# Forming the gated output in the x ring and adding x back with accumulating DMAs, with per-slot semaphores and an unrolled ScalarE loop

A Trainium2 kernel in raw Bass, reviewed for correctness before it was run.

## The reference

~~~python
import numpy as np
import jax
import jax.numpy as jnp
def _softmax(x, axis=-1):
    return jax.nn.softmax(x, axis=axis)
def _gelu(x):
    return jax.nn.gelu(x, approximate=True)
def _silu(x):
    return jax.nn.silu(x)
def _sigmoid(x):
    return jax.nn.sigmoid(x)
def _layernorm(x, axis=-1, eps=1e-05):
    m = jnp.mean(x, axis=axis, keepdims=True)
    v = jnp.var(x, axis=axis, keepdims=True)
    return (x - m) / jnp.sqrt(v + eps)
def _scatter_add(tgt, idx, src, axis=0):
    return tgt.at[idx].add(src)
def _segment_sum(src, seg, n):
    return jax.ops.segment_sum(src, seg, n)
kernel_name = 'mk_recurrent_d1_jaxref_r4_ec451e'
def setup_inputs(seed: int=0):
    np.random.seed(seed)
    _w = jnp.asarray
    def _L0_attn_setup():
        import jax, jax.numpy as jnp
        import numpy as np
        B, S, D = (4, 512, 256)
        key = jax.random.key(seed)
        kx, kq, kk, kv = jax.random.split(key, 4)
        bound = float(np.sqrt(6.0 / (D + D)))
        return {'x': jax.random.normal(kx, (B, S, D), dtype=jnp.float32), 'WQ': jax.random.uniform(kq, (D, D), jnp.float32, -bound, bound), 'WK': jax.random.uniform(kk, (D, D), jnp.float32, -bound, bound), 'WV': jax.random.uniform(kv, (D, D), jnp.float32, -bound, bound)}
    _L0_attn_in = _L0_attn_setup()
    def _L0_ffn_setup():
        import jax, jax.numpy as jnp
        import numpy as np
        E = 8
        G = 4
        LG = 2
        TOPK = 2
        ROUTE_SCALE = 1.0
        def _grouped_mm(x, w, counts):
            counts = counts.astype(jnp.int32)
            if hasattr(jax.lax, 'ragged_dot'):
                return jax.lax.ragged_dot(x, w, counts)
            offs = jnp.cumsum(counts)
            eid = jnp.searchsorted(offs, jnp.arange(x.shape[0]), side='right')
            oh = jax.nn.one_hot(eid, w.shape[0], dtype=x.dtype)
            return jnp.einsum('nd,ne,edh->nh', x, oh, w)
        key = jax.random.key(seed)
        ks = jax.random.split(key, 8)
        bs, slen, dim, hid, shid = (2, 512, 256, 128, 256)
        std = 0.02
        return {'x': jax.random.normal(ks[0], (bs, slen, dim), jnp.float32), 'w_gate': jax.random.normal(ks[1], (E, dim), jnp.float32) * std, 'w1': jax.random.normal(ks[2], (E, dim, hid), jnp.float32) * std, 'w2': jax.random.normal(ks[3], (E, hid, dim), jnp.float32) * std, 'w3': jax.random.normal(ks[4], (E, dim, hid), jnp.float32) * std, 'sw1': jax.random.normal(ks[5], (shid, dim), jnp.float32) * std, 'sw2': jax.random.normal(ks[6], (dim, shid), jnp.float32) * std, 'sw3': jax.random.normal(ks[7], (shid, dim), jnp.float32) * std, 'expert_bias': jnp.zeros((E,), jnp.float32)}
    _L0_ffn_in = _L0_ffn_setup()
    _d = {'L0_attn_x': _L0_attn_in['x'], 'L0_attn_WQ': _L0_attn_in['WQ'], 'L0_attn_WK': _L0_attn_in['WK'], 'L0_attn_WV': _L0_attn_in['WV'], 'L0_ffn_w_gate': _L0_ffn_in['w_gate'], 'L0_ffn_w1': _L0_ffn_in['w1'], 'L0_ffn_w2': _L0_ffn_in['w2'], 'L0_ffn_w3': _L0_ffn_in['w3'], 'L0_ffn_sw1': _L0_ffn_in['sw1'], 'L0_ffn_sw2': _L0_ffn_in['sw2'], 'L0_ffn_sw3': _L0_ffn_in['sw3'], 'L0_ffn_expert_bias': _L0_ffn_in['expert_bias']}
    _x0 = _d['L0_attn_x']
    _d['L0_attn_x'] = jax.random.normal(jax.random.fold_in(jax.random.key(seed), 1), (8, 512, 256), dtype=_x0.dtype)
    del _x0
    return _d
def reference(L0_attn_x, L0_attn_WQ, L0_attn_WK, L0_attn_WV, L0_ffn_w_gate, L0_ffn_w1, L0_ffn_w2, L0_ffn_w3, L0_ffn_sw1, L0_ffn_sw2, L0_ffn_sw3, L0_ffn_expert_bias):
    def _L0_attn_ref(x, WQ, WK, WV):
        import jax, jax.numpy as jnp
        import numpy as np
        B, S, D = (4, 512, 256)
        dk = WQ.shape[1]
        q = x @ WQ
        k = x @ WK
        v = x @ WV
        scores = jnp.einsum('bsd,btd->bst', q, k) / jnp.sqrt(jnp.asarray(dk, x.dtype))
        s = x.shape[1]
        causal = jnp.tril(jnp.ones((s, s), dtype=bool))
        scores = jnp.where(causal[None, :, :], scores, jnp.asarray(-jnp.inf, x.dtype))
        attention = jax.nn.softmax(scores, axis=-1)
        return jnp.einsum('bst,btd->bsd', attention, v)
    def _L0_ffn_ref(x, w_gate, w1, w2, w3, sw1, sw2, sw3, expert_bias):
        import jax, jax.numpy as jnp
        import numpy as np
        E = 8
        G = 4
        LG = 2
        TOPK = 2
        ROUTE_SCALE = 1.0
        def _grouped_mm(x, w, counts):
            counts = counts.astype(jnp.int32)
            if hasattr(jax.lax, 'ragged_dot'):
                return jax.lax.ragged_dot(x, w, counts)
            offs = jnp.cumsum(counts)
            eid = jnp.searchsorted(offs, jnp.arange(x.shape[0]), side='right')
            oh = jax.nn.one_hot(eid, w.shape[0], dtype=x.dtype)
            return jnp.einsum('nd,ne,edh->nh', x, oh, w)
        bs, slen, dim = x.shape
        xf = x.reshape(-1, dim)
        N = xf.shape[0]
        logits = xf @ w_gate.T
        scores = jax.nn.softmax(logits.astype(jnp.float32), axis=-1)
        original = scores
        s = (scores + expert_bias).reshape(N, G, E // G)
        group_scores = jax.lax.top_k(s, 2)[0].sum(-1)
        top_groups = jax.lax.top_k(group_scores, LG)[1]
        keep = jnp.zeros((N, G), bool).at[jnp.arange(N)[:, None], top_groups].set(True)
        masked = jnp.where(keep[:, :, None], s, -jnp.inf).reshape(N, E)
        topk_idx = jax.lax.top_k(masked, TOPK)[1]
        weights = (jnp.take_along_axis(original, topk_idx, axis=1) * ROUTE_SCALE).astype(x.dtype)
        counts = jnp.bincount(topk_idx.reshape(-1), length=E)
        flat_idx = topk_idx.reshape(-1)
        routed_in = xf[flat_idx]
        routed_in = (routed_in.astype(jnp.float32) * weights.reshape(-1, 1)).astype(x.dtype)
        h = jax.nn.silu(_grouped_mm(routed_in, w1, counts)) * _grouped_mm(routed_in, w3, counts)
        routed_out = _grouped_mm(h, w2, counts)
        shared = jax.nn.silu(xf @ sw1.T) * (xf @ sw3.T) @ sw2.T
        out = shared.at[flat_idx].add(routed_out)
        return out.reshape(bs, slen, dim)
    x = L0_attn_x
    xn = _layernorm(x, axis=-1)
    s = _L0_attn_ref(xn, L0_attn_WQ, L0_attn_WK, L0_attn_WV)
    g = _silu(_L0_ffn_ref(xn, L0_ffn_w_gate, L0_ffn_w1, L0_ffn_w2, L0_ffn_w3, L0_ffn_sw1, L0_ffn_sw2, L0_ffn_sw3, L0_ffn_expert_bias))
    x = x + s * g
    return x
_drawn_inputs = setup_inputs
def setup_inputs(seed=0):
    import zlib
    import numpy as np
    out = dict(_drawn_inputs(seed))
    spreads = {'L0_ffn_expert_bias': (0.0, 0.8)}
    factors = {'L0_attn_WQ': 8.0,
     'L0_attn_WK': 8.0,
     'L0_attn_WV': 8.0,
     'L0_ffn_w_gate': 8.0,
     'L0_ffn_w1': 8.0,
     'L0_ffn_w2': 8.0,
     'L0_ffn_w3': 8.0,
     'L0_ffn_sw1': 8.0,
     'L0_ffn_sw2': 8.0,
     'L0_ffn_sw3': 8.0}
    for name, (base, spread) in spreads.items():
        noise = np.random.default_rng([zlib.crc32(name.encode()), seed]).standard_normal(out[name].shape)
        drawn = base * np.exp(spread * noise) if base else spread * noise
        out[name] = jnp.asarray(drawn.astype(out[name].dtype))
    for name, factor in factors.items():
        out[name] = (out[name] * factor).astype(out[name].dtype)
    return out
~~~

## The kernel before

This version passed the check below.

Parts that the change does not touch are left out, as marked.

~~~python
from contextlib import ExitStack
import concourse.bass as bass
import concourse.mybir as mybir
F32 = mybir.dt.float32
F32R = mybir.dt.float32r
BF16 = mybir.dt.bfloat16
ALU = mybir.AluOpType
ACT = mybir.ActivationFunctionType
AX = mybir.AxisListType
P = 128
EPS = 1e-5
MASKED = -3.0e38
DROPPED = 1.0e38
def build(nc, x, WQ, WK, WV, w_gate, w1, w2, w3, sw1, sw2, sw3, expert_bias, out):
    B, S, D = x.shape
    E, _, H = w1.shape
    T = S // P
    C = D // P
    NT = B * T
    NTOK = B * S
    VG = D + E
    K = 2
    NR = NT * K
    RB = NR // B
    RG = RB // 2
    PAIRS = E * E
    G = 4
    assert S == 512 and D == 256 and H == P and E == 8 and PAIRS == 64 and RG == 4
    with ExitStack() as ctx:
        def sb(name, shape, dt=F32):
            return ctx.enter_context(nc.sbuf_tensor(name, shape, dt))
        def sem(name):
            return ctx.enter_context(nc.semaphore(name))
        bank = [ctx.enter_context(nc.psum_tensor(f"bank{i}", [P, 512], F32)) for i in range(8)]
# ... lines 35 to 62 left out
        WVG_lo = sb("WVG_lo", [P, C, VG], F32R)
        x_ring = sb("x_ring", [P, 2, T, D])
        xn = sb("xn", [P, T, D])
        probs = sb("probs", [P, 2, S])
# ... lines 67 to 75 left out
        XT, VV, QT, PT = 2 * C * S, 2 * 2 * T * VG, 2 * C * S, 2 * 2 * S
# ... lines 77 to 81 left out
        SW, HT, SS, OH, PO = 2 * 3 * C * D, 2 * C * S, 2 * RG * 2 * H, RG * P, 2 * RG * PAIRS
# ... lines 83 to 94 left out
        A_T = sb("A_T", [P, P], F32R)
        B_T = sb("B_T", [P, PAIRS])
# ... lines 97 to 99 left out
        h_full = w13_flat[:, C * S:2 * C * S].rearrange("p (c s) -> p c s", c=C)
        gate = w13_flat[:, 2 * C * S:3 * C * S].rearrange("p (t d) -> p t d", t=T)
        row_silu = w13_flat[:, 3 * C * S:4 * C * S].rearrange("p (g r d) -> p g r d", g=2, r=RG)
        w_rows = sb("w_rows", [P, NR])
# ... lines 104 to 109 left out
        RT = NT * E
        ra, rb, rc, rs = [raw_flat[:, n * RT:(n + 1) * RT].rearrange("p (t e) -> p t e", e=E) for n in range(4)]
        scratch_end = [4 * RT]
        def scratch(n):
            scratch_end[0] += n
            return raw_flat[:, scratch_end[0] - n:scratch_end[0]]
        beats = scratch(T * G * 2 * G).rearrange("p (t g u h) -> p t g u h", t=T, g=G, u=2)
        rank = scratch(T * G).rearrange("p (t g) -> p t g", t=T)
        left = scratch(T * E).rearrange("p (t e) -> p t e", t=T)
        best = scratch(T * E).rearrange("p (t e) -> p t e", t=T)
        picked = scratch(T * K * E).rearrange("p (t k e) -> p t k e", t=T, k=K)
        w_picked = scratch(T * K * E).rearrange("p (t k e) -> p t k e", t=T, k=K)
        largest = scratch(T)
        e_of = sb("e_of", [P, NT, K])
        at_least = sb("at_least", [P, NT, K, E], BF16)
        ends = sb("ends", [P, E])
        at_or_past = raw_flat[:, 0:NR * (E - 1)].rearrange("p (r e) -> p r e", e=E - 1)
        g_of = raw_flat[:, 2 * RT:2 * RT + NR]
        sum_w, pair_out = raw_flat[:, 0:H], raw_flat[:, H:H + PAIRS]
        names = """x0_half0 x0_half1 w_loaded x_loaded out_stored last_stored experts_loaded
            const_part const_ready wq_turned wq_ready wk_ready m_summed m_hi_ready m_ready wvg_hi wvg_ready gate_turned
            stats_part stats_done rstd_part rstd_done centered xn0_tiles xn_done x_turned x_hi x_lo xT_copied
            v_summed v_hi v_lo logits_kept q_summed q_hi q_lo scores_done max_done exp_done
            p_turned pT_hi pT_lo pv_done inv_done attn_kept
            sw_turned sw_hi sw_ready xn8_ready tables_summed b_kept a_split a_turned a_ready
            route logits_max shifted route_exp inv_sum scored counted rows_ready
            h1_done h3_done h_silu_done h_mult_done h_hi h_lo o_done gate_done gated summed
            bc_done one_hot_done gathered rows_silu rows_hi rows_lo pair_one_hot_done accumulated0 accumulated1
            inv_part wqk_loaded sum_ready sum_turned pairs_ready last_tile_done last_gate_done last_gated last_summed bias_loaded""".split()
        s = {n: sem(n) for n in names}
        x_v = x.rearrange("b (t p) d -> b p t d", p=P)
        out_v = out.rearrange("b (t p) d -> b p t d", p=P)
        block = ctx.enter_context(nc.Block())
        LOOP1 = B - 2
        LAST_PIECES = (slice(0, 2), slice(2, 3), slice(3, 4))
        WARM_UP = 18
        ROUTE = 20
        ROUTED = 2 + ROUTE * B
        def sequence(i):
            return 0 if isinstance(i, int) and i == B - 1 else i + 1
        @block.sync
        def _(sp):
            def load_x(b, slot_b):
                sp.dma_start(x_ring[:, slot_b % 2, :, :], x_v[b, :, :, :]).then_inc(s["x_loaded"], 16)
            for half in range(2):
                t2 = slice(2 * half, 2 * half + 2)
                sp.dma_start(x_ring[:, 0, t2, :], x_v[0, :, t2, :]).then_inc(s[f"x0_half{half}"], 16)
            for n, w in enumerate((WQ, WK)):
                sp.dma_start(raw_qkv[:, n, :, :], w.rearrange("(c p) k -> p c k", p=P)).then_inc(s["wqk_loaded"], 16)
            sp.dma_start(raw_qkv[:, 2, :, :], WV.rearrange("(c p) k -> p c k", p=P)).then_inc(s["w_loaded"], 16)
            sp.dma_start(raw_gate[:, :], w_gate).then_inc(s["w_loaded"], 16)
            sp.dma_start(bias_bc[:, :], expert_bias.unsqueeze(0).to_broadcast([P, E])).then_inc(s["bias_loaded"], 16)
            load_x(1, 1)
            def copy_xT(b):
                sp.wait_ge(s["x_lo"], C * (b + 1))
                for h, dst in enumerate((xT_hi_all, xT_lo_all)):
                    sp.dma_start(dst[:, b, :, :].bitcast(F32), xT[:, h, :, :].bitcast(F32)).then_inc(s["xT_copied"], 16)
            def step(b):
                sp.wait_ge(s["xn_done"], b + 1)
                sp.wait_ge(s["x_loaded"], 16 * b + 16)
                load_x(b + 2, b)
                copy_xT(b)
            step(0)
            for n, w in enumerate((sw1, sw3, sw2)):
                sp.dma_start(raw_sw[:, n, :, :], w.rearrange("(c p) k -> p c k", p=P)).then_inc(s["experts_loaded"], 16)
            for n, w in enumerate((w1, w3)):
                sp.dma_start(w13[:, n, :, :, :], w.rearrange("e (c p) h -> p e c h", p=P)).then_inc(s["experts_loaded"], 16)
            sp.dma_start(w2_sb[:, :, :], w2.rearrange("e h d -> h e d")).then_inc(s["experts_loaded"], 16)
            with sp.Fori(1, LOOP1) as b:
                step(b)
            copy_xT(B - 2)
            copy_xT(B - 1)
            def reload_x(i):
                sp.wait_ge(s["x_loaded"], 16 * (B + i - 1))
                load_x(sequence(i), i)
            sp.wait_ge(s["xn_done"], B)
            reload_x(0)
            reload_x(1)
            def store(i):
                sp.wait_ge(s["summed"], i + 1)
                sp.dma_start(out_v[sequence(i), :, :, :], x_ring[:, i % 2, :, :]).then_inc(s["out_stored"], 16)
                sp.wait_ge(s["out_stored"], 16 * (i + 1))
            with sp.Fori(0, B - 3) as i:
                store(i)
                reload_x(i + 2)
            store(B - 3)
            reload_x(B - 1)
            store(B - 2)
            for n in (1, 0, 2):
                tiles = LAST_PIECES[n]
                if n == 0:
                    sp.wait_ge(s["summed"], B)
                else:
                    sp.wait_ge(s["last_summed"], n)
                sp.dma_start(out_v[0, :, tiles, :], x_ring[:, (B - 1) % 2, tiles, :]).then_inc(s["last_stored"], 16)
            sp.wait_ge(s["last_stored"], 16 * len(LAST_PIECES))
        @block.gpsimd
        def _(pool):
            def made(ins):
                ins.then_inc(s["const_part"], 1)
            made(nc.gpsimd.memset(ident[:, :], 0.0))
            made(nc.gpsimd.memset(causal_bf[:, :], 0.0))
            made(nc.gpsimd.memset(before[:, :, :], 1.0))
            made(nc.gpsimd.memset(neg_half[:, :], -0.5))
            made(nc.gpsimd.memset(eps[:, :], EPS))
            made(nc.gpsimd.memset(zero_bf[:, :], 0.0))
            made(nc.gpsimd.memset(ones_bf[:, :], 1.0))
            pool.wait_ge(s["const_part"], 7)
            made(nc.gpsimd.affine_select(out=ident[:, :], in_=ident[:, :], compare_op=ALU.not_equal, fill=1.0, base=0,
                                         pattern=[[-1, P]], channel_multiplier=1))
            made(nc.gpsimd.affine_select(out=causal_bf[:, :], in_=causal_bf[:, :], compare_op=ALU.is_ge, fill=MASKED,
                                         base=0, pattern=[[-1, P]], channel_multiplier=1))
            made(nc.gpsimd.affine_select(out=before[:, :, :], in_=before[:, :, :], compare_op=ALU.is_ge, fill=0.0, base=-1,
                                         pattern=[[1, G], [-1, G]], channel_multiplier=0))
            pool.wait_ge(s["const_part"], 10)
            nc.gpsimd.tensor_copy(ident_bf[:, :], ident[:, :]).then_inc(s["const_ready"], 1)
            def rstd_of(b):
                pool.wait_ge(s["stats_done"], b + 1)
                nc.gpsimd.tensor_tensor(var_eps[:, :], mv[:, :, 1], eps[:, :], ALU.add).then_inc(s["rstd_part"], 1)
                pool.wait_ge(s["rstd_part"], b + 1)
                if not isinstance(b, int) or b > 0:
                    pool.wait_ge(s["xn_done"], b)
                nc.gpsimd.tensor_tensor(rstd[:, :], var_eps[:, :], neg_half[:, :], ALU.pow).then_inc(s["rstd_done"], 1)
            def normalise(n, half):
                t2 = slice(2 * half, 2 * half + 2)
                if half == 0:
                    pool.wait_ge(s["x_turned"], C * n)
                nc.gpsimd.tensor_tensor(xn[:, t2, :], x_ring[:, n % 2, t2, :], mv[:, t2, 0:1].to_broadcast([P, 2, D]),
                                        ALU.subtract).then_inc(s["centered"], 1)
                pool.wait_ge(s["centered"], 2 * n - 3 + half)
                ins = nc.gpsimd.tensor_tensor(xn[:, t2, :], xn[:, t2, :], rstd[:, t2].unsqueeze(2).to_broadcast([P, 2, D]),
                                              ALU.mult)
                if half == 1:
                    ins.then_inc(s["xn_done"], 1)
            def iota(dst, pattern, base, mult):
                nc.gpsimd.iota(dst, pattern=pattern, base=base, channel_multiplier=mult,
                               allow_small_or_imprecise_dtypes=True).then_inc(s["const_ready"], 1)
            rstd_of(0)
# ... lines 248 to 252 left out
            def keep_logits(b):
                pool.wait_ge(s["v_lo"], T * (b + 1))
                nc.gpsimd.tensor_tensor(logits[:, bass.ds(b * T, T), :], v_ring[:, b % 2, 0, :, D:VG].bitcast(F32),
                                        v_ring[:, b % 2, 1, :, D:VG].bitcast(F32), ALU.add).then_inc(s["logits_kept"], 1)
            def shift_logits(b):
                tiles = bass.ds(b * T, T)
                pool.wait_ge(s["logits_max"], b + 1)
                nc.gpsimd.tensor_tensor(ra[:, tiles, :], logits[:, tiles, :], l_max[:, tiles].unsqueeze(2).to_broadcast([P, T, E]),
                                        ALU.subtract).then_inc(s["shifted"], 1)
            def score(b):
                tiles = bass.ds(b * T, T)
                pool.wait_ge(s["inv_sum"], b + 1)
                nc.gpsimd.tensor_tensor(rc[:, tiles, :], rb[:, tiles, :], l_inv[:, tiles].unsqueeze(2).to_broadcast([P, T, E]),
                                        ALU.mult).then_inc(s["scored"], 1)
                pool.wait_ge(s["scored"], 3 * b + 1)
                nc.gpsimd.tensor_tensor(rs[:, tiles, :], rc[:, tiles, :], bias_bc[:, :].unsqueeze(1).to_broadcast([P, T, E]),
                                        ALU.add).then_inc(s["scored"], 1)
                pool.wait_ge(s["scored"], 3 * b + 2)
                both = rs[:, tiles, :].rearrange("p t (g u) -> p t g u", u=2)
                nc.gpsimd.tensor_tensor(gs[:, tiles, :], both[:, :, :, 0], both[:, :, :, 1], ALU.add).then_inc(s["scored"], 1)
            rstd_of(1)
            keep_logits(0)
            pool.wait_ge(s["bias_loaded"], 16)
            with pool.Fori(0, LOOP1) as b:
                shift_logits(b)
                rstd_of(b + 2)
                normalise(b + 2, 0)
                normalise(b + 2, 1)
                score(b)
                keep_logits(b + 1)
            shift_logits(B - 2)
            score(B - 2)
            keep_logits(B - 1)
            shift_logits(B - 1)
            score(B - 1)
            def add_x(i):
                pool.wait_ge(s["x_loaded"], 16 * (B + i))
                pool.wait_ge(s["gated"], 2 * (i + 1))
                slot = x_ring[:, i % 2, :, :]
                nc.gpsimd.tensor_tensor(slot, slot, gate[:, :, :], ALU.add).then_inc(s["summed"], 1)
            with pool.Fori(0, B - 1) as i:
                add_x(i)
            pool.wait_ge(s["x_loaded"], 16 * (2 * B - 1))
            pool.wait_ge(s["last_gated"], 1)
            slot = x_ring[:, (B - 1) % 2, LAST_PIECES[0], :]
            nc.gpsimd.tensor_tensor(slot, slot, gate[:, LAST_PIECES[0], :], ALU.add).then_inc(s["summed"], 1)
        @block.tensor
        def _(pe):
            def mm(dst, lhsT, rhs, start, stop, **kw):
                return nc.tensor.matmul(dst, lhsT, rhs, start=start, stop=stop, skip_group_check=True, **kw)
            def split_products(dst, terms, onto=False):
                last = len(terms) - 1
                for n, (lh, ll, rh, rl) in enumerate(terms):
                    mm(dst, lh, rh, n == 0 and not onto, False)
                    mm(dst, lh, rl, False, False)
                    ins = mm(dst, ll, rh, False, n == last)
                return ins
            pe.wait_ge(s["const_part"], 7)
            for _ in range(WARM_UP):
                mm(bank[7][:, 0:D], zero_bf[:, 0:P], zero_bf[:, :], True, True)
            pe.wait_ge(s["const_ready"], 1)
            pe.wait_ge(s["wqk_loaded"], 16 * 2)
            for n in range(2):
                for kc in range(C):
# ... lines 317 to 319 left out
                ins.then_inc(s["wq_turned"], 1)
            pe.wait_ge(s["w_loaded"], 16 * 2)
            for dc in range(C):
                ins = nc.tensor.transpose(bank[2][:, dc * E:(dc + 1) * E], raw_gate[:, dc * P:(dc + 1) * P], ident[0:E, 0:E])
# ... lines 324 to 326 left out
            def turn_x0():
                for t in range(T):
                    if t < T - 1:
                        pe.wait_ge(s["xn0_tiles"], t + 1)
                    else:
                        pe.wait_ge(s["xn_done"], 1)
                    for c in range(C):
                        ins = nc.tensor.transpose(x_bank[c][:, t * P:(t + 1) * P], xn[:, t, c * P:(c + 1) * P], ident[:, :])
                        if t == T - 1:
                            ins.then_inc(s["x_turned"], 1)
            def turn_x(b, c):
                pe.wait_ge(s["xn_done"], b + 1)
                if not isinstance(b, int) or b > 0:
                    pe.wait_ge(s["q_lo"], C * b)
                for t in range(T):
                    ins = nc.tensor.transpose(x_bank[c][:, t * P:(t + 1) * P], xn[:, t, c * P:(c + 1) * P], ident[:, :])
                ins.then_inc(s["x_turned"], 1)
            def values(b, t):
                tok = slice(t * P, (t + 1) * P)
                dst = v_bank
                if isinstance(b, int) and b == 0:
                    dst = first_v_banks[t]
                else:
                    pe.wait_ge(s["v_lo"], T * b + t)
                if t == 0:
# ... lines 352 to 359 left out
            def scores(b, i):
                if i == 0:
                    pe.wait_ge(s["q_lo"], C * (b + 1))
                    pe.wait_ge(s["xT_copied"], 32 * (b + 1))
                if i >= 2 or not isinstance(b, int) or b > 0:
                    pe.wait_ge(s["exp_done"], T * b + i - 1)
                n = (i + 1) * P
# ... lines 367 to 429 left out
            def turn_sw(n):
                if n == 0:
                    pe.wait_ge(s["experts_loaded"], 16 * 6)
                pe.wait_ge(*((s["q_lo"], C * B) if n < 2 else (s["v_lo"], T * B)))
                for kc in range(C):
                    for dc in range(C):
# ... lines 436 to 467 left out
            def hidden(i, hc, w, dst, done):
                b = sequence(i)
                if not isinstance(i, int) or i > 0:
                    pe.wait_ge(s["h_mult_done"], C * i + hc - (C - 1))
                hid = slice(hc * P, (hc + 1) * P)
                split_products(dst[hc][:, :], [(swT[:, 0, w, c, hid], swT[:, 1, w, c, hid], xT_hi_all[:, b, c, :], xT_lo_all[:, b, c, :])
                                               for c in range(C)]).then_inc(s[done], 1)
            def routed_out():
                mm(o_bank[:, 0:D], zero_bf[:, 0:P], zero_bf[:, :], True, False)
                pe.wait_ge(s["pairs_ready"], 1)
                for g in range(E):
                    mm(o_bank[0:8, 0:D], pair_out[:, g * 8:(g + 1) * 8], w2_sb[:, g, :], False, False)
            def out_tile(t, dst, onto=False):
                tok = slice(t * P, (t + 1) * P)
                return split_products(dst, [(hT[:, 0, c, tok], hT[:, 1, c, tok], swT[:, 0, 2, c, :], swT[:, 1, 2, c, :])
                                            for c in range(C)], onto=onto)
            def shared_out(i, half):
                if half == 0:
                    pe.wait_ge(s["h_lo"], C * (i + 1))
                if half == 1 or not isinstance(i, int) or 0 < i < B - 1:
                    pe.wait_ge(s["gate_done"], 2 * i + half)
                for u in range(2):
                    ins = out_tile(2 * half + u, o_bank[:, u * D:(u + 1) * D], onto=isinstance(i, int) and i == B - 1 and u == 0)
                ins.then_inc(s["o_done"], 1)
            def spread_pairs(i, g):
                if g == 1 or not isinstance(i, int) or i > 0:
# ... lines 494 to 568 left out
            accumulate(i, 1)
            pe.wait_ge(s["sum_ready"], 1)
            nc.tensor.transpose(bc_bank[:, 0:PAIRS], sum_w[0:PAIRS, :], ident[0:PAIRS, 0:PAIRS]).then_inc(s["sum_turned"], 1)
            pe.wait_ge(s["gate_done"], 2 * i)
            routed_out()
            shared_out(i, 0)
            pe.wait_ge(s["rows_silu"], RB * B)
            for t, dst in ((2, g_bank), (3, bc_bank)):
                out_tile(t, dst[:, 0:D]).then_inc(s["last_tile_done"], 1)
        @block.scalar
        def _(act):
# ... lines 580 to 618 left out
            def exp_logits(b):
                tiles = bass.ds(b * T, T)
                act.wait_ge(s["shifted"], b + 1)
                nc.scalar.activation(rb[:, tiles, :], ra[:, tiles, :], ACT.Exp).then_inc(s["route_exp"], 1)
            act.wait_ge(s["w_loaded"], 16 * 2)
            copy(WVG_hi[:, :, 0:D], raw_qkv[:, 2, :, :]).then_inc(s["wvg_hi"], 1)
            act.wait_ge(s["wq_turned"], 1)
# ... lines 626 to 663 left out
            step(0)
            with act.Fori(1, LOOP1) as b:
                step(b)
            step(B - 2)
# ... lines 668 to 693 left out
            copy(A_stack, x_bank[0][:, 0:P]).then_inc(s["a_ready"], 1)
            h1_bank, h3_bank, o_bank, bc_bank, g_bank, acc_bank = bank[0:2], bank[2:4], bank[4], bank[5], bank[6], bank[7]
            def silu_hidden(i, hc):
                act.wait_ge(s["h1_done"], C * i + hc + 1)
                if not isinstance(i, int) or i > 0:
                    act.wait_ge(s["h_mult_done"], C * i + hc - (C - 1))
                nc.scalar.activation(h_silu[:, hc, :], h1_bank[hc][:, :], ACT.Silu).then_inc(s["h_silu_done"], 1)
            def h_high(i, hc):
                act.wait_ge(s["h_mult_done"], C * i + hc + 1)
                if not isinstance(i, int) or i > 0:
                    act.wait_ge(s["o_done"], 2 * i)
                copy(hT[:, 0, hc, :], h_full[:, hc, :]).then_inc(s["h_hi"], 1)
            def silu_rows(i, g):
                act.wait_ge(s["route"], ROUTED)
                act.wait_ge(s["gathered"], 2 * i + g + 1)
                if not isinstance(i, int) or i > 0:
                    act.wait_ge(s["rows_lo"], 2 * i + g - 1)
                for j in range(RG):
                    r = g * RG + j
                    nc.scalar.activation(row_silu[:, g, j, :], g_bank[:, j * H:(j + 1) * H], ACT.Silu,
                                         scale=w_rows[:, bass.ds(i * RB + r, 1)]).then_inc(s["rows_silu"], 1)
            def rows_high(i, g):
                act.wait_ge(s["rows_silu"], RB * i + RG * (g + 1))
                if not isinstance(i, int) or i > 0:
                    act.wait_ge(s[f"accumulated{g}"], i)
                for j in range(RG):
                    weight = w_rows[:, :].rearrange("p (t k) -> p t k", k=K)[:, bass.ds(i * T + (g * RG + j) // K, 1), j % K]
                    ins = copy(silu_split[:, g, j, 0, :], row_silu[:, g, j, :], scale=weight)
                ins.then_inc(s["rows_hi"], 1)
            def silu_out(i, half):
                act.wait_ge(s["o_done"], 2 * i + half + 1)
                if not isinstance(i, int) or i > 0:
                    act.wait_ge(s["summed"], i)
                nc.scalar.activation(gate[:, 2 * half:2 * half + 2, :].rearrange("p t d -> p (t d)"), o_bank[:, :],
                                     ACT.Silu).then_inc(s["gate_done"], 1)
            silu_hidden(0, 0)
            h_high(0, 0)
            silu_rows(0, 0)
            silu_hidden(0, 1)
            rows_high(0, 0)
            silu_rows(0, 1)
            h_high(0, 1)
            rows_high(0, 1)
            def step2(i):
                silu_hidden(i, 0)
                silu_out(i - 1, 0)
                silu_rows(i, 0)
                rows_high(i, 0)
                silu_hidden(i, 1)
                silu_rows(i, 1)
                silu_out(i - 1, 1)
                h_high(i, 0)
                h_high(i, 1)
                rows_high(i, 1)
            with act.Fori(1, B - 1) as i:
                step2(i)
            i = B - 1
            silu_hidden(i, 0)
            silu_rows(i, 0)
            rows_high(i, 0)
            silu_rows(i, 1)
            silu_out(i - 1, 0)
            rows_high(i, 1)
            silu_hidden(i, 1)
            silu_out(i - 1, 1)
            h_high(i, 0)
            h_high(i, 1)
            silu_out(i, 0)
            for t, src in ((2, g_bank), (3, bc_bank)):
                act.wait_ge(s["last_tile_done"], t - 1)
                nc.scalar.activation(gate[:, t, :], src[:, 0:D], ACT.Silu).then_inc(s["last_gate_done"], 1)
        @block.vector
        def _(dve):
# ... lines 767 to 770 left out
            def stats(b, t):
                if isinstance(b, int) and b == 0:
                    dve.wait_ge(s[f"x0_half{t // 2}"], 16)
                elif t == 0:
                    dve.wait_ge(s["x_loaded"], 16 * (b + 1) - 16)
                if t == T - 1 and (not isinstance(b, int) or b > 2):
                    dve.wait_ge(s["centered"], 2 * b - 4)
                ins = nc.vector.bn_stats(bn[:, t, :], x_ring[:, b % 2, t, :])
                if t == T - 1:
                    ins.then_inc(s["stats_part"], 1)
            def mean_var(b):
                dve.wait_ge(s["const_ready"], 1)
                dve.wait_ge(s["stats_part"], b + 1)
                if not isinstance(b, int) or b > 0:
                    dve.wait_ge(s["rstd_part"], b)
                for t in range(T):
                    ins = nc.vector.bn_aggr(mv[:, t, :], bn[:, t, :])
                ins.then_inc(s["stats_done"], 1)
            def scale_x(b, t):
                if t == 0:
                    dve.wait_ge(s["rstd_done"], b + 1)
                    if b > 0:
                        dve.wait_ge(s["x_turned"], C * b)
                ins = nc.vector.tensor_scalar(xn[:, t, :], x_ring[:, b, t, :], mv[:, t, 0:1], rstd[:, t:t + 1],
                                              ALU.subtract, ALU.mult)
                if t == T - 1:
                    ins.then_inc(s["xn_done"], 1)
                elif b == 0:
                    ins.then_inc(s["xn0_tiles"], 1)
            def x_low(b, c):
                dve.wait_ge(s["x_hi"], C * b + c + 1)
                low(xT[:, 1, c, :], x_bank[c][:, :], xT[:, 0, c, :]).then_inc(s["x_lo"], 1)
            def v_low(b, t):
                src = first_v_banks[t] if isinstance(b, int) and b == 0 else v_bank
                dve.wait_ge(s["v_hi"], T * b + t + 1)
                low(v_ring[:, b % 2, 1, t, :], src[:, 0:VG], v_ring[:, b % 2, 0, t, :]).then_inc(s["v_lo"], 1)
# ... lines 807 to 826 left out
            def logits_sum(b):
                dve.wait_ge(s["route_exp"], b + 1)
                tiles = bass.ds(b * T, T)
                nc.vector.tensor_reduce(l_sum[:, tiles], rb[:, tiles, :], AX.X, ALU.add).then_inc(s["inv_part"], 1)
            def logits_inv(b):
                dve.wait_ge(s["inv_part"], b + 1)
                tiles = bass.ds(b * T, T)
                nc.vector.reciprocal(l_inv[:, tiles], l_sum[:, tiles]).then_inc(s["inv_sum"], 1)
# ... lines 835 to 889 left out
            dve.wait_ge(s["route"], 1)
            nc.vector.tensor_tensor(pair_of_partition[:, :], partition[:, :], upper[:, :], ALU.add).then_inc(s["route"], 1)
            x_low(0, 0)
            x_low(0, 1)
# ... lines 894 to 989 left out
            nc.vector.tensor_tensor(xn8[:, :, :], xT_hi_all[:, 0, :, 0:8].bitcast(F32), xT_lo_all[:, 0, :, 0:8].bitcast(F32),
                                    ALU.add).then_inc(s["xn8_ready"], 1)
            also(2)
            invert(b, 0)
# ... lines 994 to 1026 left out
            dve.wait_ge(s["counted"], 1)
            nc.vector.tensor_reduce(ends[:, :], bank[5][:, 0:P].rearrange("p (r e) -> p e r", e=E), AX.X, ALU.add
                                    ).then_inc(s["route"], 1)
            dve.wait_ge(s["route"], ROUTED + 1)
            nc.vector.tensor_tensor(at_or_past, row_id[:, :, :].rearrange("p t k -> p (t k)").unsqueeze(2).to_broadcast([P, NR, E - 1]),
                                    ends[:, 0:E - 1].unsqueeze(1).to_broadcast([P, NR, E - 1]), ALU.is_ge).then_inc(s["route"], 1)
            dve.wait_ge(s["route"], ROUTED + 2)
            nc.vector.tensor_reduce(g_of, at_or_past, AX.X, ALU.add).then_inc(s["route"], 1)
            dve.wait_ge(s["route"], ROUTED + 3)
            nc.vector.scalar_tensor_tensor(out=pair_rows[:, :], in0=g_of, scalar=float(E),
                                           in1=e_of[:, :, :].rearrange("p t k -> p (t k)"),
                                           op0=ALU.mult, op1=ALU.add).then_inc(s["rows_ready"], 1)
            h1_bank, h3_bank, o_bank, bc_bank, g_bank, acc_bank = bank[0:2], bank[2:4], bank[4], bank[5], bank[6], bank[7]
            def pair_one_hots(i, g):
                if not isinstance(i, int) or i > 0:
                    dve.wait_ge(s[f"accumulated{g}"], i)
                elif g == 0:
                    dve.wait_ge(s["rows_ready"], 1)
                nc.vector.tensor_tensor(pair_one_hot[:, g, :, :], iota_pair[:, :].unsqueeze(1).to_broadcast([P, RG, PAIRS]),
                                        pair_rows[:, bass.ds(i * RB + g * RG, RG)].unsqueeze(2).to_broadcast([P, RG, PAIRS]),
                                        ALU.is_equal).then_inc(s["pair_one_hot_done"], 1)
            def one_hot(i, g):
                dve.wait_ge(s["bc_done"], 2 * i + g + 1)
                if not isinstance(i, int) or i > 0:
                    dve.wait_ge(s["gathered"], 2 * i + g - 1)
                nc.vector.tensor_scalar(one_hot_T[:, g, :], bc_bank[:, :], pair_of_partition[:, 0:1], None,
                                        ALU.is_equal).then_inc(s["one_hot_done"], 1)
            def h_mult(i, hc):
                dve.wait_ge(s["h_silu_done"], C * i + hc + 1)
                dve.wait_ge(s["h3_done"], C * i + hc + 1)
                if not isinstance(i, int) or i > 0:
                    dve.wait_ge(s["h_lo"], C * i + hc + 1 - C)
                nc.vector.tensor_tensor(h_full[:, hc, :], h3_bank[hc][:, :], h_silu[:, hc, :], ALU.mult).then_inc(s["h_mult_done"], 1)
            def h_low(i, hc):
                dve.wait_ge(s["h_hi"], C * i + hc + 1)
                low(hT[:, 1, hc, :], h_full[:, hc, :], hT[:, 0, hc, :]).then_inc(s["h_lo"], 1)
            def rows_low(i, g):
                dve.wait_ge(s["rows_hi"], 2 * i + g + 1)
                for j in range(RG):
                    ins = nc.vector.scalar_tensor_tensor(out=silu_split[:, g, j, 1, :], in0=row_silu[:, g, j, :],
                                                         scalar=w_rows[:, bass.ds(i * RB + g * RG + j, 1)],
                                                         in1=silu_split[:, g, j, 0, :].bitcast(F32),
                                                         op0=ALU.mult, op1=ALU.subtract)
                ins.then_inc(s["rows_lo"], 1)
            def gate_attn(i, half):
                dve.wait_ge(s["gate_done"], 2 * i + half + 1)
                b = sequence(i)
                g2 = gate[:, 2 * half:2 * half + 2, :]
                return nc.vector.tensor_tensor(g2, g2, attn_all[:, bass.ds(b * T + 2 * half, 2), :], ALU.mult)
            pair_one_hots(0, 0)
            h_mult(0, 0)
            one_hot(0, 0)
            one_hot(0, 1)
            h_low(0, 0)
            dve.wait_ge(s["tables_summed"], 8)
            nc.vector.tensor_copy(B_T[:, :], bank[7][:, 0:PAIRS]).then_inc(s["b_kept"], 1)
            h_mult(0, 1)
            rows_low(0, 0)
            h_low(0, 1)
            pair_one_hots(0, 1)
            def step2(i):
                one_hot(i, 0)
                rows_low(i - 1, 1)
                gate_attn(i - 1, 0).then_inc(s["gated"], 1)
                one_hot(i, 1)
                h_mult(i, 0)
                pair_one_hots(i, 0)
                rows_low(i, 0)
                h_mult(i, 1)
                gate_attn(i - 1, 1).then_inc(s["gated"], 1)
                h_low(i, 0)
                pair_one_hots(i, 1)
                h_low(i, 1)
            with dve.Fori(1, B - 1) as i:
                step2(i)
            i = B - 1
            one_hot(i, 0)
            pair_one_hots(i, 0)
            rows_low(i - 1, 1)
            one_hot(i, 1)
            h_mult(i, 0)
            pair_one_hots(i, 1)
            rows_low(i, 0)
            gate_attn(i - 1, 0).then_inc(s["gated"], 1)
            rows_low(i, 1)
            h_mult(i, 1)
            dve.wait_ge(s["accumulated0"], B)
            dve.wait_ge(s["accumulated1"], B)
            nc.vector.tensor_reduce(sum_w[0:PAIRS, :], acc_bank[0:PAIRS, 0:2 * H].rearrange("p (h d) -> p d h", h=2),
                                    AX.X, ALU.add).then_inc(s["sum_ready"], 1)
            dve.wait_ge(s["sum_turned"], 1)
            nc.vector.tensor_tensor(pair_out, bc_bank[:, 0:PAIRS], B_T[:, :], ALU.mult).then_inc(s["pairs_ready"], 1)
            gate_attn(i - 1, 1).then_inc(s["gated"], 1)
            h_low(i, 0)
            h_low(i, 1)
            dve.wait_ge(s["x_loaded"], 16 * (2 * B - 1))
            def times_attn(n):
                tiles = LAST_PIECES[n]
                if n == 0:
                    dve.wait_ge(s["gate_done"], 2 * i + 1)
                else:
                    dve.wait_ge(s["last_gate_done"], n)
                nc.vector.tensor_tensor(gate[:, tiles, :], gate[:, tiles, :], attn_all[:, tiles, :], ALU.mult).then_inc(s["last_gated"], 1)
            def plus_x(n):
                tiles = LAST_PIECES[n]
                slot = x_ring[:, i % 2, tiles, :]
                dve.wait_ge(s["last_gated"], n + 1)
                nc.vector.tensor_tensor(slot, slot, gate[:, tiles, :], ALU.add).then_inc(s["last_summed"], 1)
            times_attn(0)
            times_attn(1)
            plus_x(1)
            times_attn(2)
            plus_x(2)
NAMES = ["L0_attn_x", "L0_attn_WQ", "L0_attn_WK", "L0_attn_WV", "L0_ffn_w_gate", "L0_ffn_w1", "L0_ffn_w2", "L0_ffn_w3",
         "L0_ffn_sw1", "L0_ffn_sw2", "L0_ffn_sw3", "L0_ffn_expert_bias"]
def kernel(**inputs):
    import numpy as np
    import concourse.bacc as bacc
    from concourse.bass_utils import run_bass_kernel_spmd
    nc = bacc.Bacc("TRN2", target_bir_lowering=False, num_devices=1)
    arrays, args = {}, []
    for name in NAMES:
        a = np.ascontiguousarray(inputs[name])
        arrays[f"in_{name}"] = a
        args.append(nc.dram_tensor(f"in_{name}", a.shape, mybir.dt.from_np(a.dtype), kind="ExternalInput").ap())
    out = nc.dram_tensor("out", inputs["L0_attn_x"].shape, F32, kind="ExternalOutput").ap()
# ... lines 1153 to 1156 left out
~~~

## The change

For the first seven trips of the output phase, SiLU of the FFN output is written straight into the `x_ring` slot and multiplied there by the attention output. A gpsimd accumulating DMA then adds x from DRAM. This removes a reload of x and a Pool elementwise add from each of those trips. `summed` and `out_stored` are split by slot parity so that two stores may be in flight, and the ScalarE loop is unrolled so that it can name the right semaphore. The last trip keeps the old scheme with `gate`, a loaded x and three pieces.

~~~diff
--- before.py
+++ after.py
@@ -125,18 +125,18 @@
         ends = sb("ends", [P, E])
         at_or_past = raw_flat[:, 0:NR * (E - 1)].rearrange("p (r e) -> p r e", e=E - 1)
         g_of = raw_flat[:, 2 * RT:2 * RT + NR]
         sum_w, pair_out = raw_flat[:, 0:H], raw_flat[:, H:H + PAIRS]
-        names = """x0_half0 x0_half1 w_loaded x_loaded out_stored last_stored experts_loaded
+        names = """x0_half0 x0_half1 w_loaded x_loaded out_stored0 out_stored1 last_stored experts_loaded
             const_part const_ready wq_turned wq_ready wk_ready m_summed m_hi_ready m_ready wvg_hi wvg_ready gate_turned
             stats_part stats_done rstd_part rstd_done centered xn0_tiles xn_done x_turned x_hi x_lo xT_copied
             v_summed v_hi v_lo logits_kept q_summed q_hi q_lo scores_done max_done exp_done
             p_turned pT_hi pT_lo pv_done inv_done attn_kept
             sw_turned sw_hi sw_ready xn8_ready tables_summed b_kept a_split a_turned a_ready
             route logits_max shifted route_exp inv_sum scored counted rows_ready
-            h1_done h3_done h_silu_done h_mult_done h_hi h_lo o_done gate_done gated summed
+            h1_done h3_done h_silu_done h_mult_done h_hi h_lo o_done gate_done gated summed0 summed1
             bc_done one_hot_done gathered rows_silu rows_hi rows_lo pair_one_hot_done accumulated0 accumulated1
-            inv_part wqk_loaded sum_ready sum_turned pairs_ready last_tile_done last_gate_done last_gated last_summed bias_loaded""".split()
+            inv_part wqk_loaded sum_ready sum_turned pairs_ready last_tile_done last_gate_done last_gated last_added last_summed bias_loaded""".split()
         s = {n: sem(n) for n in names}
         x_v = x.rearrange("b (t p) d -> b p t d", p=P)
         out_v = out.rearrange("b (t p) d -> b p t d", p=P)
         block = ctx.enter_context(nc.Block())
@@ -178,31 +178,24 @@
             with sp.Fori(1, LOOP1) as b:
                 step(b)
             copy_xT(B - 2)
             copy_xT(B - 1)
-            def reload_x(i):
-                sp.wait_ge(s["x_loaded"], 16 * (B + i - 1))
-                load_x(sequence(i), i)
-            sp.wait_ge(s["xn_done"], B)
-            reload_x(0)
-            reload_x(1)
             def store(i):
-                sp.wait_ge(s["summed"], i + 1)
-                sp.dma_start(out_v[sequence(i), :, :, :], x_ring[:, i % 2, :, :]).then_inc(s["out_stored"], 16)
-                sp.wait_ge(s["out_stored"], 16 * (i + 1))
-            with sp.Fori(0, B - 3) as i:
+                sp.wait_ge(s[f"summed{i % 2}"], 16 * (i // 2 + 1))
+                sp.dma_start(out_v[sequence(i), :, :, :], x_ring[:, i % 2, :, :]).then_inc(s[f"out_stored{i % 2}"], 16)
+            for i in range(B - 2):
                 store(i)
-                reload_x(i + 2)
-            store(B - 3)
-            reload_x(B - 1)
+            sp.wait_ge(s["out_stored1"], 16 * (B // 2 - 1))
+            load_x(sequence(B - 1), B - 1)
             store(B - 2)
             for n in (1, 0, 2):
                 tiles = LAST_PIECES[n]
                 if n == 0:
-                    sp.wait_ge(s["summed"], B)
+                    sp.wait_ge(s["last_added"], 1)
                 else:
                     sp.wait_ge(s["last_summed"], n)
                 sp.dma_start(out_v[0, :, tiles, :], x_ring[:, (B - 1) % 2, tiles, :]).then_inc(s["last_stored"], 16)
+            sp.wait_ge(s["out_stored0"], 16 * (B // 2))
             sp.wait_ge(s["last_stored"], 16 * len(LAST_PIECES))
         @block.gpsimd
         def _(pool):
             def made(ins):
@@ -285,18 +278,16 @@
             keep_logits(B - 1)
             shift_logits(B - 1)
             score(B - 1)
             def add_x(i):
-                pool.wait_ge(s["x_loaded"], 16 * (B + i))
                 pool.wait_ge(s["gated"], 2 * (i + 1))
-                slot = x_ring[:, i % 2, :, :]
-                nc.gpsimd.tensor_tensor(slot, slot, gate[:, :, :], ALU.add).then_inc(s["summed"], 1)
-            with pool.Fori(0, B - 1) as i:
+                pool.dma_start(x_ring[:, i % 2, :, :], x_v[sequence(i), :, :, :], accum_op=ALU.add).then_inc(s[f"summed{i % 2}"], 16)
+            for i in range(B - 1):
                 add_x(i)
-            pool.wait_ge(s["x_loaded"], 16 * (2 * B - 1))
+            pool.wait_ge(s["x_loaded"], 16 * B)
             pool.wait_ge(s["last_gated"], 1)
             slot = x_ring[:, (B - 1) % 2, LAST_PIECES[0], :]
-            nc.gpsimd.tensor_tensor(slot, slot, gate[:, LAST_PIECES[0], :], ALU.add).then_inc(s["summed"], 1)
+            nc.gpsimd.tensor_tensor(slot, slot, gate[:, LAST_PIECES[0], :], ALU.add).then_inc(s["last_added"], 1)
         @block.tensor
         def _(pe):
             def mm(dst, lhsT, rhs, start, stop, **kw):
                 return nc.tensor.matmul(dst, lhsT, rhs, start=start, stop=stop, skip_group_check=True, **kw)
@@ -721,11 +712,14 @@
                     ins = copy(silu_split[:, g, j, 0, :], row_silu[:, g, j, :], scale=weight)
                 ins.then_inc(s["rows_hi"], 1)
             def silu_out(i, half):
                 act.wait_ge(s["o_done"], 2 * i + half + 1)
-                if not isinstance(i, int) or i > 0:
-                    act.wait_ge(s["summed"], i)
-                nc.scalar.activation(gate[:, 2 * half:2 * half + 2, :].rearrange("p t d -> p (t d)"), o_bank[:, :],
+                if isinstance(i, int) and i < 2:
+                    act.wait_ge(s["xn_done"], B - 1 + i)
+                elif i < B - 1:
+                    act.wait_ge(s[f"out_stored{i % 2}"], 16 * (i // 2))
+                to = gate if i == B - 1 else x_ring[:, i % 2, :, :]
+                nc.scalar.activation(to[:, 2 * half:2 * half + 2, :].rearrange("p t d -> p (t d)"), o_bank[:, :],
                                      ACT.Silu).then_inc(s["gate_done"], 1)
             silu_hidden(0, 0)
             h_high(0, 0)
             silu_rows(0, 0)
@@ -744,9 +738,9 @@
                 silu_out(i - 1, 1)
                 h_high(i, 0)
                 h_high(i, 1)
                 rows_high(i, 1)
-            with act.Fori(1, B - 1) as i:
+            for i in range(1, B - 1):
                 step2(i)
             i = B - 1
             silu_hidden(i, 0)
             silu_rows(i, 0)
@@ -1070,9 +1064,9 @@
                 ins.then_inc(s["rows_lo"], 1)
             def gate_attn(i, half):
                 dve.wait_ge(s["gate_done"], 2 * i + half + 1)
                 b = sequence(i)
-                g2 = gate[:, 2 * half:2 * half + 2, :]
+                g2 = x_ring[:, i % 2, 2 * half:2 * half + 2, :]
                 return nc.vector.tensor_tensor(g2, g2, attn_all[:, bass.ds(b * T + 2 * half, 2), :], ALU.mult)
             pair_one_hots(0, 0)
             h_mult(0, 0)
             one_hot(0, 0)
@@ -1118,9 +1112,9 @@
             nc.vector.tensor_tensor(pair_out, bc_bank[:, 0:PAIRS], B_T[:, :], ALU.mult).then_inc(s["pairs_ready"], 1)
             gate_attn(i - 1, 1).then_inc(s["gated"], 1)
             h_low(i, 0)
             h_low(i, 1)
-            dve.wait_ge(s["x_loaded"], 16 * (2 * B - 1))
+            dve.wait_ge(s["x_loaded"], 16 * B)
             def times_attn(n):
                 tiles = LAST_PIECES[n]
                 if n == 0:
                     dve.wait_ge(s["gate_done"], 2 * i + 1)
~~~

## The check

The check is the build for the chip, then a run in the instruction-level simulator with its race detector on. The run must end, and the outputs must be finite and agree with the reference within bounds. The ways it can end:

A. it passes
B. a data race: two accesses to the same memory (SBUF, PSUM or DRAM) that nothing orders, a PSUM bank conflict among them
C. a semaphore race: a wait that different increments can meet, or an increment or clear that is not ordered with a wait and can change what the wait sees
D. deadlock or hang: instructions wait on each other for ever, whether the build finds the cycle, the simulator stops, or the run times out
E. NaN or inf turns up in an output or on the way
F. wrong values: finite, but they differ from the reference by more than the check allows
G. a read of memory that was never written or still holds another tile's data, or an access out of bounds
H. the build refuses the kernel: no space, an operand or instruction that the hardware rules do not allow, or a check of the builder such as low-precision accumulation
I. the chip stops the program with an error

## The review, before the run

Numbers used: B = 8, T = 4. Trips run i = 0..7; trip i handles sequence i+1, and trip 7 handles sequence 0.

**First use of each slot.** Slot 0 last holds x6 and slot 1 last holds x7.
- `act.wait_ge(s["xn_done"], B - 1 + i)` asks for 7 at i = 0 and 8 at i = 1.
- `xn_done` gets two increments from `scale_x` and six from `normalise(2..7)`, so it ends at 8.
- The increment sits on the second half's multiply, behind both `centered` waits, so `normalise(6)` and `normalise(7)` have finished reading.
- The `stats` reads come earlier through `stats_done`.

**Slot reuse.** `act.wait_ge(s[f"out_stored{i % 2}"], 16 * (i // 2))` gives:
- i = 2 and 3 wait for 16, which is store 0 and store 1.
- i = 4 and 5 wait for 32, which is store 2 and store 3.
- i = 6 waits for 48 on `out_stored0`, which is store 4.

Each wait names the store two trips back on the same slot.

**Within a trip.**
- ScalarE writes a half and increments `gate_done`.
- VectorE waits for `2 * i + half + 1` and multiplies in place.
- Pool waits for `gated` at `2 * (i + 1)`, which covers both halves because VectorE does half 0 before half 1. It then issues the accumulate.
- SP waits for `16 * (i // 2 + 1)` on that parity before storing.
- `gated` totals 14 and the last `add_x` needs 14.

**DMAs sharing a semaphore.** This is the usual trap with partial increments. Accumulate i+2 follows `gated` for i+2, which follows ScalarE's wait on store i, which follows SP's full wait on accumulate i. Two DMAs on `summed0` are therefore never in flight together, and the same chain covers `out_stored0` and `out_stored1`. Compute increments no longer touch these semaphores, since `last_added` replaced the Pool one.

**The final load.** `load_x(sequence(B - 1), B - 1)` writes slot 1 after `out_stored1` ≥ 48, so stores 1, 3 and 5 have landed.
- SP no longer waits for `x_loaded` ≥ 112 itself. VectorE did so in `stats(7)`, and that reaches SP through `xn_done` 8, `silu_out(1)`, `gated`, `summed1` and SP's wait.
- `x_loaded` is 7 × 16 = 112 before this load and 128 after it. The Pool and VectorE waits of `16 * B` match.

**Trip 7.** `to = gate if i == B - 1`, so `silu_out(7, 0)` leaves the loading slot alone. `gate` has no user in an earlier trip now, so dropping the `summed` wait is safe. `gate_done` reaches 15 as `times_attn(0)` needs. The three pieces wait on `last_summed` 1, `last_added` 1 and `last_summed` 2.

**Deadlock.** Store i−2 needs VectorE's `step2(i-1)`, while `silu_out(i)` sits in ScalarE's `step2(i+1)` or its tail, so no cycle closes. SP issues the final load before it blocks on store 6. VectorE issues `gate_attn(6, 1)` before it waits for that load.

**End of run.** `out_stored0` is awaited at 64 and `last_stored` at 48. `out_stored1` was already awaited at 48.

**Indices and shapes.**
- ScalarE, Pool and SP now use Python integers, so the semaphore names resolve.
- VectorE still uses `Fori`, and `x_ring[:, i % 2, ...]` with i−1 is the kind of expression `keep_logits(b + 1)` already uses. `shift_logits` already has three dynamic operands.
- `sequence(i)` selects the same x as before.

**Accumulate legality.** The Trainium skill's DMA page makes per-element accumulation SWDGE only, and this one is issued from gpsimd. Both sides are fp32, so there is no cast. Source runs are 256 elements, and each destination element is named once. Numerically it is the same fp32 add.

**Least trusted place.** The `accum_op` DMA into SBUF is the only new kind of instruction, so builder or simulator support carries most of the residual risk. A stale use of `summed` or `out_stored` in unshown lines would also stop the build, but every reader the protocol needs is visible.

Chances: A 0.86, B 0.03, C 0.03, D 0.01, E 0.01, F 0.02, G 0.01, H 0.03, I 0.00

Forecast: A

## The result

The version passed the check. It also gave the right result on a Trainium2 chip.

## An earlier try

An earlier version of this change failed with a semaphore race:

~~~text
SemaphoreRace: Pool (I-346) increments semaphore 171:summed from 16 to 32 and is not ordered after SP (I-3198)'s wait for it >= 16, which can be met by Pool (I-344) (incremented it to 16) and also by this update: on hardware the wait may pass after either.
~~~

From that version to this one:

~~~diff
--- before.py
+++ after.py
@@ -120,26 +120,26 @@
         picked = scratch(T * K * E).rearrange("p (t k e) -> p t k e", t=T, k=K)
         w_picked = scratch(T * K * E).rearrange("p (t k e) -> p t k e", t=T, k=K)
         largest = scratch(T)
         e_of = sb("e_of", [P, NT, K])
         at_least = sb("at_least", [P, NT, K, E], BF16)
         ends = sb("ends", [P, E])
         at_or_past = raw_flat[:, 0:NR * (E - 1)].rearrange("p (r e) -> p r e", e=E - 1)
         g_of = raw_flat[:, 2 * RT:2 * RT + NR]
         sum_w, pair_out = raw_flat[:, 0:H], raw_flat[:, H:H + PAIRS]
-        names = """x0_half0 x0_half1 w_loaded x_loaded out_stored last_stored experts_loaded
+        names = """x0_half0 x0_half1 w_loaded x_loaded out_stored0 out_stored1 last_stored experts_loaded
             const_part const_ready wq_turned wq_ready wk_ready m_summed m_hi_ready m_ready wvg_hi wvg_ready gate_turned
             stats_part stats_done rstd_part rstd_done centered xn0_tiles xn_done x_turned x_hi x_lo xT_copied
             v_summed v_hi v_lo logits_kept q_summed q_hi q_lo scores_done max_done exp_done
             p_turned pT_hi pT_lo pv_done inv_done attn_kept
             sw_turned sw_hi sw_ready xn8_ready tables_summed b_kept a_split a_turned a_ready
             route logits_max shifted route_exp inv_sum scored counted rows_ready
-            h1_done h3_done h_silu_done h_mult_done h_hi h_lo o_done gate_done gated summed
+            h1_done h3_done h_silu_done h_mult_done h_hi h_lo o_done gate_done gated summed0 summed1
             bc_done one_hot_done gathered rows_silu rows_hi rows_lo pair_one_hot_done accumulated0 accumulated1
             inv_part wqk_loaded sum_ready sum_turned pairs_ready last_tile_done last_gate_done last_gated last_added last_summed bias_loaded""".split()
         s = {n: sem(n) for n in names}
         x_v = x.rearrange("b (t p) d -> b p t d", p=P)
         out_v = out.rearrange("b (t p) d -> b p t d", p=P)
         block = ctx.enter_context(nc.Block())
         LOOP1 = B - 2
         LAST_PIECES = (slice(0, 2), slice(2, 3), slice(3, 4))
         WARM_UP = 18
@@ -174,33 +174,33 @@
                 sp.dma_start(raw_sw[:, n, :, :], w.rearrange("(c p) k -> p c k", p=P)).then_inc(s["experts_loaded"], 16)
             for n, w in enumerate((w1, w3)):
                 sp.dma_start(w13[:, n, :, :, :], w.rearrange("e (c p) h -> p e c h", p=P)).then_inc(s["experts_loaded"], 16)
             sp.dma_start(w2_sb[:, :, :], w2.rearrange("e h d -> h e d")).then_inc(s["experts_loaded"], 16)
             with sp.Fori(1, LOOP1) as b:
                 step(b)
             copy_xT(B - 2)
             copy_xT(B - 1)
             def store(i):
-                sp.wait_ge(s["summed"], 16 * (i + 1))
-                sp.dma_start(out_v[sequence(i), :, :, :], x_ring[:, i % 2, :, :]).then_inc(s["out_stored"], 16)
-            with sp.Fori(0, B - 2) as i:
+                sp.wait_ge(s[f"summed{i % 2}"], 16 * (i // 2 + 1))
+                sp.dma_start(out_v[sequence(i), :, :, :], x_ring[:, i % 2, :, :]).then_inc(s[f"out_stored{i % 2}"], 16)
+            for i in range(B - 2):
                 store(i)
-            sp.wait_ge(s["out_stored"], 16 * (B - 2))
+            sp.wait_ge(s["out_stored1"], 16 * (B // 2 - 1))
             load_x(sequence(B - 1), B - 1)
             store(B - 2)
             for n in (1, 0, 2):
                 tiles = LAST_PIECES[n]
                 if n == 0:
                     sp.wait_ge(s["last_added"], 1)
                 else:
                     sp.wait_ge(s["last_summed"], n)
                 sp.dma_start(out_v[0, :, tiles, :], x_ring[:, (B - 1) % 2, tiles, :]).then_inc(s["last_stored"], 16)
-            sp.wait_ge(s["out_stored"], 16 * (B - 1))
+            sp.wait_ge(s["out_stored0"], 16 * (B // 2))
             sp.wait_ge(s["last_stored"], 16 * len(LAST_PIECES))
         @block.gpsimd
         def _(pool):
             def made(ins):
                 ins.then_inc(s["const_part"], 1)
             made(nc.gpsimd.memset(ident[:, :], 0.0))
             made(nc.gpsimd.memset(causal_bf[:, :], 0.0))
             made(nc.gpsimd.memset(before[:, :, :], 1.0))
             made(nc.gpsimd.memset(neg_half[:, :], -0.5))
@@ -274,19 +274,19 @@
                 score(b)
                 keep_logits(b + 1)
             shift_logits(B - 2)
             score(B - 2)
             keep_logits(B - 1)
             shift_logits(B - 1)
             score(B - 1)
             def add_x(i):
                 pool.wait_ge(s["gated"], 2 * (i + 1))
-                pool.dma_start(x_ring[:, i % 2, :, :], x_v[sequence(i), :, :, :], accum_op=ALU.add).then_inc(s["summed"], 16)
+                pool.dma_start(x_ring[:, i % 2, :, :], x_v[sequence(i), :, :, :], accum_op=ALU.add).then_inc(s[f"summed{i % 2}"], 16)
             for i in range(B - 1):
                 add_x(i)
             pool.wait_ge(s["x_loaded"], 16 * B)
             pool.wait_ge(s["last_gated"], 1)
             slot = x_ring[:, (B - 1) % 2, LAST_PIECES[0], :]
             nc.gpsimd.tensor_tensor(slot, slot, gate[:, LAST_PIECES[0], :], ALU.add).then_inc(s["last_added"], 1)
         @block.tensor
         def _(pe):
             def mm(dst, lhsT, rhs, start, stop, **kw):
@@ -709,21 +709,21 @@
                     act.wait_ge(s[f"accumulated{g}"], i)
                 for j in range(RG):
                     weight = w_rows[:, :].rearrange("p (t k) -> p t k", k=K)[:, bass.ds(i * T + (g * RG + j) // K, 1), j % K]
                     ins = copy(silu_split[:, g, j, 0, :], row_silu[:, g, j, :], scale=weight)
                 ins.then_inc(s["rows_hi"], 1)
             def silu_out(i, half):
                 act.wait_ge(s["o_done"], 2 * i + half + 1)
                 if isinstance(i, int) and i < 2:
                     act.wait_ge(s["xn_done"], B - 1 + i)
-                elif not isinstance(i, int) or i < B - 1:
-                    act.wait_ge(s["out_stored"], 16 * (i - 1))
-                to = gate if isinstance(i, int) and i == B - 1 else x_ring[:, i % 2, :, :]
+                elif i < B - 1:
+                    act.wait_ge(s[f"out_stored{i % 2}"], 16 * (i // 2))
+                to = gate if i == B - 1 else x_ring[:, i % 2, :, :]
                 nc.scalar.activation(to[:, 2 * half:2 * half + 2, :].rearrange("p t d -> p (t d)"), o_bank[:, :],
                                      ACT.Silu).then_inc(s["gate_done"], 1)
             silu_hidden(0, 0)
             h_high(0, 0)
             silu_rows(0, 0)
             silu_hidden(0, 1)
             rows_high(0, 0)
             silu_rows(0, 1)
             h_high(0, 1)
@@ -733,21 +733,19 @@
                 silu_out(i - 1, 0)
                 silu_rows(i, 0)
                 rows_high(i, 0)
                 silu_hidden(i, 1)
                 silu_rows(i, 1)
                 silu_out(i - 1, 1)
                 h_high(i, 0)
                 h_high(i, 1)
                 rows_high(i, 1)
-            step2(1)
-            step2(2)
-            with act.Fori(3, B - 1) as i:
+            for i in range(1, B - 1):
                 step2(i)
             i = B - 1
             silu_hidden(i, 0)
             silu_rows(i, 0)
             rows_high(i, 0)
             silu_rows(i, 1)
             silu_out(i - 1, 0)
             rows_high(i, 1)
             silu_hidden(i, 1)
~~~

## Why

**The semaphore that an earlier try lost on.** With B = 8, `add_x` issues seven accumulating DMAs. In the earlier try all of them raised one `summed` by 16. The tool reported that the update from 16 to 32 was not ordered after SP's wait for 16. By count, the update to 16 is `add_x(0)`, the update to 32 is `add_x(1)`, and the wait for 16 is `store(0)`.

Nothing in the code held `add_x(1)` behind that wait. It waits for `gated` ≥ 4. That follows `silu_out(1)`, whose slot wait is on `xn_done`, with no link to a store. Both DMAs could be in flight together. The Trainium skill's DMA page says a DMA raises its semaphore by one per engine, so the second DMA's early increments can fill the first one's count.

**What orders it now.** The line is `.then_inc(s[f"summed{i % 2}"], 16)`, with the wait `16 * (i // 2 + 1)`. The second update of `summed0` comes from `add_x(2)`:
- `add_x(2)` waits for `gated` ≥ 6.
- `gated` ≥ 6 follows `gate_attn(2, 1)`, which waits for `gate_done` ≥ 6, raised by `silu_out(2, 1)`.
- ScalarE's `act.wait_ge(s[f"out_stored{i % 2}"], 16 * (i // 2))` asks for 16 at i = 2, which is `store(0)` landed.
- SP issued `store(0)` only after its wait for `summed0` ≥ 16.

So the update to 32 comes after the wait for 16. The same chain repeats two trips later on each parity.

**`out_stored`.** `store(2)` raises `out_stored0` to 32 only after accumulate 2. That accumulate needs both halves of `silu_out(2)`, and both waited for 16 first. The earlier try waited for `16 * (i - 1)` on one semaphore, while `store(1)` could be issued without waiting for `store(0)` to land. That has the same shape, but the tool stopped at `summed`, so the fault of a shared `out_stored` alone was not run.

**The slot bytes.** Trips 0 and 1 overwrite x6 and x7. They wait for `xn_done` 7 and 8, and that increment follows `centered`, hence the last reads by `normalise`. From i = 2 the `out_stored` wait names the store two trips back on the same slot. The count that `store` uses, `16 * (i // 2 + 1)`, put there would make trip 2 wait for its own store and hang (not run).

**The last trip.** `load_x(sequence(B - 1), B - 1)` refills slot 1 after `out_stored1` ≥ 48, which is stores 1, 3 and 5. Its update takes `x_loaded` from 112 to 128, which the waits of `16 * B` match. SP's own `x_loaded` wait is gone. VectorE's `stats(7)` wait for 112 comes before its `gated` updates, and those lead to store 5. `silu_out(7, 0)` writes `gate`, and the Pool add raises `last_added`, so no compute increment mixes with a DMA count.

**No cycle.** ScalarE reaches `silu_out(i)` in `step2(i + 1)` or its tail. The store it waits for, i − 2, needs `gate_attn(i - 2, 1)` in VectorE's `step2(i - 1)`. What that trip needs from ScalarE directly stands in ScalarE's `step2(i - 1)` or before it (`rows_high(i - 2, 1)`), earlier in code.

**Not settled.** The step from the earlier try to this one split both semaphores and unrolled two loops at once, so no run shows the share of each. The calls to `stats` and `scale_x` are in lines left out. How much time the change saves is not shown.

## On a chip

A simulator pass leaves open how the chip's accumulating DMA behaves beside other accesses, since the Trainium skill's page "DMA: Bandwidth & Descriptors" says it reads its destination and writes it later with nothing holding the bytes in between. Here the semaphore chain in the code keeps other accesses to the slot out of that gap, and the version did give the right result on a Trainium2 chip.

## The review in hindsight

The forecast of A was right. The deciding step was the paragraph on DMAs that share a semaphore: "Accumulate i+2 follows `gated` for i+2, which follows ScalarE's wait on store i, which follows SP's full wait on accumulate i." That is the ordering the earlier try lacked between trips i and i+1, and the reason why splitting by parity is enough.

The `x_loaded` argument took a longer road than needed. It went through `xn_done` and `silu_out(1)`, while VectorE makes both the `stats(7)` wait and the `gated` updates itself, in order. The conclusion stands. The least trusted place, the `accum_op` DMA into SBUF, built, simulated and ran on the chip without trouble.

## What to carry to other kernels

When a compute instruction is replaced by a DMA, or a store no longer waits for its own completion, ask again whether two DMAs on one semaphore can be in flight together. For each wait on such a semaphore, find the next update of that semaphore and trace a chain that puts it after the wait or after the DMAs that the wait counts have landed. If there is none, one cure is to give each buffer slot its own semaphore, recount the thresholds per slot, and trace the chain again for each slot's semaphore.
